# A change to a kernel

A Trainium2 kernel in Tile for eight cores. Each change is traced through the code before it is run; then its result is given, and at the end why.

## The inputs

From the reference program:

~~~python
kernel_name = 'mk_adj_resnorm_d4_adj_r2_96770b'
~~~

The reference program's inputs, by name, type and shape, before any split over the cores:

~~~text
x: bfloat16 [8, 1024, 256]
adj: bfloat16 [8, 1024, 1024]
L0_gnn_W: bfloat16 [256, 512]
L1_gnn_Wv: bfloat16 [256, 256]
L1_gnn_bv: bfloat16 [256]
L1_gnn_aw: bfloat16 [512, 1]
L1_gnn_ab: bfloat16 [1]
L1_gnn_Wk: bfloat16 [3, 256, 256]
L1_gnn_bk: bfloat16 [3, 256]
L2_gnn_W1: bfloat16 [256, 256]
L2_gnn_b1: bfloat16 [256]
L2_gnn_W2: bfloat16 [256, 256]
L2_gnn_b2: bfloat16 [256]
L2_gnn_W3: bfloat16 [256, 256]
L2_gnn_b3: bfloat16 [256]
L3_gnn_Wq: bfloat16 [256, 256]
L3_gnn_bq: bfloat16 [256]
L3_gnn_Wk: bfloat16 [256, 256]
L3_gnn_bk: bfloat16 [256]
L3_gnn_Wv: bfloat16 [256, 256]
L3_gnn_bv: bfloat16 [256]
L3_gnn_Wo: bfloat16 [256, 256]
L3_gnn_bo: bfloat16 [256]
~~~

## The kernel

This version passes the check below.

~~~python
from contextlib import ExitStack
from concourse import mybir, bass
from concourse.masks import make_identity
BF = mybir.dt.bfloat16
F32 = mybir.dt.float32
AF = mybir.ActivationFunctionType
ALU = mybir.AluOpType
N, F, NT, H, D = 1024, 256, 8, 8, 32
def input_shard_spec():
    ax = ("core_a", "core_b", "hbm")
    return {"x": (ax, None, None), "adj": (ax, None, None)}
def kernel(tc, ins, outs):
    nc = tc.nc
    out = outs[0]
    with tc.sbuf_pool(name="cst", bufs=1) as C, \
            tc.sbuf_pool(name="wrk", bufs=3) as W, \
            ExitStack() as ES:
        PG = ES.enter_context(tc.psum_pool(name="pg", bufs=1))
        def ps_s(dtype=F32):
            return PS.tile([128, 1024], dtype, name="pss", tag="S", bufs=2)
        def ps_t(shape, dtype=F32):
            return PS.tile(shape, dtype, name="pst", tag="T", bufs=3)
        def ps_o(shape, dtype=F32):
            return PS.tile(shape, dtype, name="pso", tag="O", bufs=1)
        MS = tc.manual_schedule(engines={mybir.EngineType.PE, mybir.EngineType.Activation, mybir.EngineType.DVE})
        MS.__enter__()
        A = C.tile([128, NT, N], BF, name="A")
        X0 = C.tile([128, NT, F], BF, name="X0", tag="X03")
        W0 = C.tile([128, 2, 512], BF, name="W0")
        xsrc = ins["x"][0].rearrange("(t p) f -> p t f", p=128)
        nc.sync.dma_start(out=X0[:, 0:4], in_=xsrc[:, 0:4])
        nc.scalar.dma_start(out=W0[:], in_=ins["L0_gnn_W"].rearrange("(t p) f -> p t f", p=128))
        nc.sync.dma_start(out=X0[:, 4:8], in_=xsrc[:, 4:8])
        for i in range(NT):
            nc.sync.dma_start(out=A[:, i, :], in_=ins["adj"][0, i * 128:(i + 1) * 128, :])
        WV1 = C.tile([128, 2, 256], BF, name="WV1")
        AWB = C.tile([128, 512], BF, name="AWB")
        BVB = C.tile([128, 256], BF, name="BVB")
        ABB = C.tile([128, 1], BF, name="ABB")
        WK = C.tile([128, 2, 3, 256], BF, name="WK")
        BKB = C.tile([128, 3, 256], BF, name="BKB")
        W2 = C.tile([128, 3, 2, 256], BF, name="W2")
        B3 = C.tile([128, 256], BF, name="B3")
        WQ = C.tile([128, 4, 2, 256], BF, name="WQ")
        BV3 = C.tile([128, 256], BF, name="BV3")
        BO3 = C.tile([128, 256], BF, name="BO3")
        BR = C.tile([8, 128], BF, name="BR")
        nc.sync.dma_start(out=WV1[:], in_=ins["L1_gnn_Wv"].rearrange("(t p) f -> p t f", p=128))
        nc.sync.dma_start(out=AWB[:], in_=ins["L1_gnn_aw"].rearrange("f o -> o f").broadcast_to([128, 512]))
        nc.sync.dma_start(out=BVB[:], in_=ins["L1_gnn_bv"].rearrange("(o f) -> o f", o=1).broadcast_to([128, 256]))
        nc.sync.dma_start(out=ABB[:], in_=ins["L1_gnn_ab"].rearrange("(o f) -> o f", o=1).broadcast_to([128, 1]))
        for k in range(3):
            nc.sync.dma_start(out=WK[:, :, k, :], in_=ins["L1_gnn_Wk"][k].rearrange("(t p) f -> p t f", p=128))
        for k in range(3):
            nc.sync.dma_start(out=BKB[:, k, :], in_=ins["L1_gnn_bk"][k:k + 1, :].broadcast_to([128, 256]))
        for k, nm in enumerate(["L2_gnn_W1", "L2_gnn_W2", "L2_gnn_W3"]):
            nc.sync.dma_start(out=W2[:, k], in_=ins[nm].rearrange("(t p) f -> p t f", p=128))
        for k, nm in enumerate(["L2_gnn_b1", "L2_gnn_b2", "L3_gnn_bq", "L3_gnn_bk"]):
            nc.sync.dma_start(out=BR[2 * k:2 * k + 2, :], in_=ins[nm].rearrange("(t p) -> t p", t=2))
        for k, nm in enumerate(["L3_gnn_Wq", "L3_gnn_Wk", "L3_gnn_Wv", "L3_gnn_Wo"]):
            nc.sync.dma_start(out=WQ[:, k], in_=ins[nm].rearrange("(t p) f -> p t f", p=128))
        for tl, nm in [(B3, "L2_gnn_b3"), (BV3, "L3_gnn_bv"), (BO3, "L3_gnn_bo")]:
            nc.sync.dma_start(out=tl[:], in_=ins[nm].rearrange("(o f) -> o f", o=1).broadcast_to([128, 256]))
        ONE = C.tile([128, 128], BF, name="ONE")
        nc.vector.memset(ONE[:], 1.0)
        ID = C.tile([128, 128], BF, name="ID")
        make_identity(nc, ID[:])
        MH = C.tile([128, 2], F32, name="MH")
        nc.gpsimd.memset(MH[:], -0.5)
        LNE = C.tile([128, 1], F32, name="LNE")
        nc.gpsimd.memset(LNE[:], -27.631021115928547)
        ONE7 = C.tile([128, 128], BF, name="ONE7")
        nc.gpsimd.memset(ONE7[:], 1.0 / 128)
        UU = C.tile([128, NT, 513], BF, name="UU")
        nc.gpsimd.memset(UU[:, :, 512:513], 1.0)
        ZX = C.tile([128, NT, 513], BF, name="ZX", tag="XWK")
        nc.gpsimd.memset(ZX[:, :, 512:513], 1.0)
        V = C.tile([128, NT, H, D + 1], BF, name="V")
        nc.gpsimd.memset(V[:, :, :, D:D + 1], 1.0)
        def copy(e, dst, src):
            if e == "v":
                nc.vector.tensor_copy(out=dst, in_=src)
            else:
                nc.scalar.copy(out=dst, in_=src)
        def stats(ys):
            n = len(ys)
            mv = W.tile([128, 2, 2], F32, name="mv")
            st = W.tile([128, 2, 6], F32, name="st")
            for a, y in enumerate(ys):
                nc.vector.bn_stats(out=st[:, a, :], in_=y)
            for a in range(n):
                nc.vector.bn_aggr(out=mv[:, a, :], in_=st[:, a, :])
            ve = W.tile([128, 2], F32, name="ve")
            rs = W.tile([128, 2], F32, name="rs")
            nc.gpsimd.tensor_scalar(out=ve[:, 0:n], in0=mv[:, 0:n, 1], scalar1=1e-5, scalar2=None, op0=ALU.add)
            nc.gpsimd.tensor_tensor(out=rs[:, 0:n], in0=ve[:, 0:n], in1=MH[:, 0:n], op=ALU.pow)
            return mv, rs
        def apply_v(dst, y, mv, rs, a):
            nc.vector.tensor_scalar(out=dst, in0=y, scalar1=mv[:, a, 0:1], scalar2=rs[:, a:a + 1], op0=ALU.subtract, op1=ALU.mult)
        def apply_a(Xd, t0, ys, mv, rs):
            n = len(ys)
            nb = W.tile([128, 2], F32, name="nb")
            nc.vector.scalar_tensor_tensor(out=nb[:, 0:n], in0=mv[:, 0:n, 0], scalar=-1.0, in1=rs[:, 0:n], op0=ALU.mult, op1=ALU.mult)
            for a in range(n):
                nc.scalar.activation(out=Xd[:, t0 + a, :], in_=ys[a], func=AF.Identity, bias=nb[:, a:a + 1], scale=rs[:, a:a + 1])
        def xT_tiles(xT, Xt, t0, n, e):
            pt = bank([128, 2, 256], BF)
            for a in range(n):
                for f in range(2):
                    nc.tensor.transpose(pt[:, f, a * 128:(a + 1) * 128], Xt[:, t0 + a, f * 128:(f + 1) * 128], ID[:])
            copy(e, xT[:, :, t0 * 128:(t0 + n) * 128], pt[:, :, 0:n * 128])
        PA, LN = {}, {}
        def bank(shape, dtype=F32):
            return PG.tile(shape, dtype, name="pg", tag="B", bufs=7)
        def agg(i, lhs, rhs, n, js=range(NT)):
            if i not in PA:
                PA[i] = bank([128, n])
            for j in js:
                nc.tensor.matmul(PA[i][:], lhsT=lhs[:, j, i * 128:(i + 1) * 128], rhs=rhs(j), start=(j == 0), stop=(j == NT - 1))
        def post_a(p, r, add, fast):
            LN[p] = t = W.tile([128, 2, 256], F32, name="y2")
            for a in range(2):
                i = 2 * p + a
                if fast:
                    nc.vector.scalar_tensor_tensor(out=t[:, a, :], in0=PA[i][:, 0:256], scalar=r[:, i:i + 1], in1=add[:, i, 0:256], op0=ALU.mult, op1=ALU.add)
                else:
                    nc.scalar.activation(out=t[:, a, :], in_=PA[i][:, 0:256], func=AF.Copy, scale=r[:, i:i + 1])
                    nc.gpsimd.tensor_tensor(out=t[:, a, :], in0=t[:, a, :], in1=add[:, i, 0:256], op=ALU.add)
        def post_b(p, Xres):
            t = LN[p]
            nc.vector.scalar_tensor_tensor(out=t[:], in0=t[:], scalar=0.0, in1=Xres[:, 2 * p:2 * p + 2, :], op0=ALU.max, op1=ALU.add)
            LN[p] = (t,) + stats([t[:, 0, :], t[:, 1, :]])
        def post_c(p, Xd, fast):
            t, mv, rs = LN[p]
            if fast:
                for a in range(2):
                    apply_v(Xd[:, 2 * p + a, :], t[:, a, :], mv, rs, a)
            else:
                apply_a(Xd, 2 * p, [t[:, 0, :], t[:, 1, :]], mv, rs)
        warm = PG.tile([128, 4, 128], F32, name="warm", tag="O", bufs=1)
        def heat(n):
            for _ in range(n):
                nc.tensor.matmul(warm[:], lhsT=ONE[:], rhs=ONE[:].unsqueeze(1).broadcast_to([128, 4, 128]), start=True, stop=True)
        heat(11)
        xT0 = C.tile([128, 2, N], BF, name="xT0", tag="xT", bufs=2)
        W0T = C.tile([128, 2, 2, 256], BF, name="W0T")
        AT = C.tile([128, NT, N], BF, name="AT")
        X1 = C.tile([128, NT, F], BF, name="X1", tag="ev2")
        xT1 = C.tile([128, 2, N], BF, name="xT1", tag="xT", bufs=2)
        def adj_t(i):
            pt = bank([128, NT, 128], BF)
            for j in range(NT):
                nc.tensor.transpose(pt[:, j, :], A[:, i, j * 128:(j + 1) * 128], ID[:])
            nc.vector.tensor_copy(out=AT[:, :, i * 128:(i + 1) * 128], in_=pt[:])
        for p in range(2):
            xT_tiles(xT0, X0, 2 * p, 2, "va"[p % 2])
        for f in range(2):
            pt = bank([128, 2, 256], BF)
            for q, hf in enumerate((0, 1)):
                for o in range(2):
                    nc.tensor.transpose(pt[:, q, o * 128:(o + 1) * 128], W0[:, o, hf * 256 + f * 128: hf * 256 + (f + 1) * 128], ID[:])
            copy("va"[f], W0T[:, f], pt[:])
        for p in range(2, 4):
            xT_tiles(xT0, X0, 2 * p, 2, "va"[p % 2])
        for t in range(NT):
            pu = bank([128, 2, 256])
            for f in range(2):
                nc.tensor.matmul(pu[:], lhsT=xT0[:, f, t * 128:(t + 1) * 128], rhs=W0T[:, f], start=(f == 0), stop=(f == 1))
            nc.scalar.copy(out=UU[:, t, 0:512], in_=pu[:].rearrange("p a f -> p (a f)"))
            adj_t(t)
        R0 = C.tile([128, NT], F32, name="R0")
        def recip0(p):
            for i in (2 * p, 2 * p + 1):
                nc.vector.tensor_scalar(out=R0[:, i:i + 1], in0=PA[i][:, 256:257], scalar1=1e-6, scalar2=None, op0=ALU.max)
            nc.vector.reciprocal(out=R0[:, 2 * p:2 * p + 2], in_=R0[:, 2 * p:2 * p + 2])
        WJI = C.tile([128, 2, 2], F32, name="WJI")
        CB = C.tile([128, 1], F32, name="CB")
        CB2 = C.tile([128, 2], F32, name="CB2")
        WJB = C.tile([128, 2, 2], BF, name="WJB")
        WIB = C.tile([128, 2, 128], BF, name="WIB")
        BKS = C.tile([128, 256], F32, name="BKS")
        def score_w():
            scr = W.tile([128, 256], F32, name="scr", bufs=1)
            for f in range(2):
                for k in range(2):
                    nc.vector.tensor_tensor_reduce(out=scr[:], in0=WV1[:, f, :], in1=AWB[:, k * 256:(k + 1) * 256],
                                                   op0=ALU.mult, op1=ALU.add, scale=1.0, scalar=0.0, accum_out=WJI[:, f, k:k + 1])
            for k in range(2):
                nc.vector.tensor_tensor_reduce(out=scr[:], in0=BVB[:], in1=AWB[:, k * 256:(k + 1) * 256],
                                               op0=ALU.mult, op1=ALU.add, scale=1.0, scalar=0.0, accum_out=CB2[:, k:k + 1])
            nc.vector.tensor_copy(out=WJB[:], in_=WJI[:])
            nc.vector.tensor_scalar(out=CB[:], in0=CB2[:, 0:1], scalar1=CB2[:, 1:2], scalar2=None, op0=ALU.add)
            for f in range(2):
                nc.vector.tensor_scalar(out=WIB[:, f, :], in0=ONE[:], scalar1=WJI[:, f, 1:2], scalar2=None, op0=ALU.mult)
            nc.vector.tensor_tensor(out=CB[:], in0=CB[:], in1=ABB[:], op=ALU.add)
            nc.gpsimd.tensor_tensor(out=BKS[:], in0=BKB[:, 0, :], in1=BKB[:, 1, :], op=ALU.add)
            nc.gpsimd.tensor_tensor(out=BKS[:], in0=BKS[:], in1=BKB[:, 2, :], op=ALU.add)
        SJ = C.tile([128, NT], F32, name="SJ")
        ESJ = C.tile([128, NT], F32, name="ESJ")
        EPS = C.tile([128, NT], F32, name="EPS")
        SI = {}
        AL = C.tile([128, NT, N], BF, name="AL", tag="AE")
        XW0 = C.tile([128, NT, 256], BF, name="XW0", tag="ev6")
        psj = PG.tile([128, NT, 2], F32, name="psj", tag="O", bufs=1)
        def sj(p):
            for t in (2 * p, 2 * p + 1):
                for f in range(2):
                    nc.tensor.matmul(psj[:, t, :], lhsT=xT1[:, f, t * 128:(t + 1) * 128], rhs=WJB[:, f, :], start=(f == 0), stop=(f == 1))
            q = slice(2 * p, 2 * p + 2)
            nc.vector.tensor_scalar(out=SJ[:, q], in0=psj[:, q, 0], scalar1=CB[:], scalar2=None, op0=ALU.add)
            nc.scalar.activation(out=ESJ[:, q], in_=SJ[:, q], func=AF.Exp, scale=0.2)
            nc.scalar.activation(out=EPS[:, q], in_=psj[:, q, 1], func=AF.Exp, bias=LNE[:], scale=-0.2)
        def si(hf):
            SI[hf] = ps = bank([128, 512])
            for f in range(2):
                nc.tensor.matmul(ps[:], lhsT=WIB[:, f, :], rhs=xT1[:, f, hf * 512:(hf + 1) * 512], start=(f == 0), stop=(f == 1))
        EX = {}
        def alpha_e(j, hf):
            EX[j, hf] = e = W.tile([128, N], BF, name="e", tag="bw", bufs=8)[:, 0:512]
            nc.scalar.activation(out=e, in_=SI[hf][:], func=AF.Exp, bias=SJ[:, j:j + 1], scale=0.8)
        def alpha_m(j, hf):
            cs = slice(hf * 512, (hf + 1) * 512)
            e = EX[j, hf]
            nc.vector.tensor_scalar(out=e, in0=e, scalar1=ESJ[:, j:j + 1], scalar2=None, op0=ALU.max)
            nc.vector.tensor_tensor(out=AL[:, j, cs], in0=e, in1=AT[:, j, cs], op=ALU.mult)
        def alpha(j, hf):
            alpha_e(j, hf)
            alpha_m(j, hf)
        def xw(j):
            pz = bank([128, 512])
            for f in range(2):
                nc.tensor.matmul(pz[:], lhsT=xT1[:, f, j * 128:(j + 1) * 128], rhs=WK[:, f, 1:3, :], start=(f == 0), stop=(f == 1))
            px = bank([128, 256])
            for f in range(2):
                nc.tensor.matmul(px[:], lhsT=xT1[:, f, j * 128:(j + 1) * 128], rhs=WK[:, f, 0, :], start=(f == 0), stop=(f == 1))
            nc.scalar.copy(out=ZX[:, j, 0:512], in_=pz[:])
            nc.vector.tensor_tensor(out=XW0[:, j, :], in0=px[:], in1=BKS[:], op=ALU.add)
        agg0 = lambda i: agg(i, AT, lambda j: UU[:, j, 256:513], 257)
        score_w()
        for p in range(4):
            agg0(2 * p)
            agg0(2 * p + 1)
        recip0(0)
        post_a(0, R0, UU, True)
        recip0(1)
        post_a(1, R0, UU, False)
        post_b(0, X0)
        recip0(2)
        post_a(2, R0, UU, False)
        post_c(0, X1, False)
        xT_tiles(xT1, X1, 0, 2, "a")
        post_b(1, X0)
        recip0(3)
        post_a(3, R0, UU, True)
        sj(0)
        xw(0)
        xw(1)
        post_c(1, X1, False)
        xT_tiles(xT1, X1, 2, 2, "a")
        post_b(3, X0)
        sj(1)
        si(0)
        post_b(2, X0)
        alpha(0, 0)
        alpha(1, 0)
        xw(2)
        xw(3)
        post_c(3, X1, True)
        xT_tiles(xT1, X1, 6, 2, "v")
        post_c(2, X1, False)
        xT_tiles(xT1, X1, 4, 2, "v")
        sj(3)
        sj(2)
        si(1)
        for j in range(2, 6):
            alpha(j, 0)
        xw(4)
        xw(5)
        alpha(6, 0)
        alpha(7, 0)
        xw(6)
        xw(7)
        RD = C.tile([128, NT], F32, name="RD")
        Y = C.tile([128, NT, 256], BF, name="Y", tag="ev0")
        PA.clear()
        def mid1(p):
            for i in (2 * p, 2 * p + 1):
                nc.vector.tensor_tensor(out=RD[:, i:i + 1], in0=PA[i][:, 256:257], in1=EPS[:, i:i + 1], op=ALU.add)
            nc.vector.reciprocal(out=RD[:, 2 * p:2 * p + 2], in_=RD[:, 2 * p:2 * p + 2])
            for i in (2 * p, 2 * p + 1):
                nc.vector.scalar_tensor_tensor(out=Y[:, i, :], in0=PA[i][:, 0:256], scalar=RD[:, i:i + 1], in1=ZX[:, i, 0:256], op0=ALU.mult, op1=ALU.add)
        z2 = lambda j: ZX[:, j, 256:513]
        agg1 = lambda i: agg(i, AL, z2, 257)
        agg1(0)
        agg1(1)
        for j in range(3):
            alpha(j, 1)
        agg1(2)
        agg1(3)
        mid1(0)
        for j in range(3, 8):
            alpha(j, 1)
        mid1(1)
        agg1(4)
        agg1(5)
        mid1(2)
        agg1(6)
        agg1(7)
        mid1(3)
        WQT = C.tile([128, 4, 2, 256], BF, name="WQT")
        for k in range(4):
            pt = bank([128, 2, 256], BF)
            for f in range(2):
                for o in range(2):
                    nc.tensor.transpose(pt[:, f, o * 128:(o + 1) * 128], WQ[:, k, o, f * 128:(f + 1) * 128], ID[:])
            nc.scalar.copy(out=WQT[:, k], in_=pt[:])
        pb = bank([128, 8], BF)
        nc.tensor.transpose(pb[:], BR[:], ID[0:8, 0:8])
        BT = C.tile([128, 8], F32, name="BT")
        nc.scalar.copy(out=BT[:], in_=pb[:])
        BTS = C.tile([128, 2], F32, name="BTS")
        nc.vector.tensor_scalar(out=BTS[:], in0=BT[:, 4:6], scalar1=2.0 * (D ** -0.5), scalar2=None, op0=ALU.mult)
        X2 = C.tile([128, NT, F], BF, name="X2", tag="ev1")
        xT2 = C.tile([128, 2, N], BF, name="xT2", tag="xT", bufs=2)
        SP = [C.tile([128, NT, 256], BF, name=f"sp{k}", tag=("ev3", "ev4", "ev3")[k]) for k in range(2)]
        def support(hT, k, p):
            ps = bank([128, 2, 256])
            for a in range(2):
                t = 2 * p + a
                for f in range(2):
                    nc.tensor.matmul(ps[:, a, :], lhsT=hT[:, f, t * 128:(t + 1) * 128], rhs=W2[:, k, f, :], start=(f == 0), stop=(f == 1))
            copy("av"[p % 2], SP[k][:, 2 * p:2 * p + 2, :], ps[:])
        PA.clear()
        yr = lambda j: Y[:, j, :]
        for i in range(4):
            agg(i, AL, yr, 256, range(6))
        for i in range(4):
            agg(i, AL, yr, 256, range(6, 8))
        for i in range(4, 8):
            agg(i, AL, yr, 256)
        post_a(0, RD, XW0, True)
        post_a(1, RD, XW0, False)
        post_b(0, X1)
        post_a(2, RD, XW0, False)
        post_c(0, X2, False)
        xT_tiles(xT2, X2, 0, 2, "a")
        support(xT2, 0, 0)
        post_b(1, X1)
        post_c(1, X2, False)
        xT_tiles(xT2, X2, 2, 2, "a")
        support(xT2, 0, 1)
        post_a(3, RD, XW0, True)
        post_b(3, X1)
        post_b(2, X1)
        PH = {}
        def hid(k, nh, hb, ms):
            if (k, nh, hb) not in PH:
                PH[k, nh, hb] = bank([128, 512])
            for m in ms:
                nc.tensor.matmul(PH[k, nh, hb][:], lhsT=SP[k][:, m, hb * 128:(hb + 1) * 128], rhs=AT[:, m, nh * 512:(nh + 1) * 512],
                                 start=(m == 0), stop=(m == NT - 1))
        def act(k, nh, hb):
            dst = HT[k][:, hb, nh * 512:(nh + 1) * 512]
            src = PH[k, nh, hb][:]
            b = BT[:, 2 * k + hb:2 * k + hb + 1]
            if hb == 0:
                nc.vector.tensor_scalar(out=dst, in0=src, scalar1=b, scalar2=0.0, op0=ALU.add, op1=ALU.max)
            else:
                nc.scalar.activation(out=dst, in_=src, func=AF.Relu, bias=b, scale=1.0)
        HT = {}
        R = range
        for nh in R(2):
            for hb in R(2):
                hid(0, nh, hb, R(4))
        post_c(3, X2, True)
        xT_tiles(xT2, X2, 6, 2, "a")
        post_c(2, X2, False)
        xT_tiles(xT2, X2, 4, 2, "v")
        support(xT2, 0, 3)
        support(xT2, 0, 2)
        HT[0] = C.tile([128, 2, N], BF, name="hT0", tag="xT", bufs=2)
        for nh in R(2):
            for hb in R(2):
                hid(0, nh, hb, R(4, 8))
                act(0, nh, hb)
        support(HT[0], 1, 0)
        support(HT[0], 1, 1)
        support(HT[0], 1, 2)
        support(HT[0], 1, 3)
        SP.append(C.tile([128, NT, 256], BF, name="sp2", tag="ev3"))
        HT[1] = C.tile([128, 2, N], BF, name="hT1", tag="xT", bufs=2)
        for hb in R(2):
            hid(1, 0, hb, R(4))
        for hb in R(2):
            hid(1, 0, hb, R(4, 8))
            act(1, 0, hb)
        hid(1, 1, 0, R(8))
        act(1, 1, 0)
        hid(1, 1, 1, R(4))
        support(HT[1], 2, 0)
        support(HT[1], 2, 1)
        hid(1, 1, 1, R(4, 8))
        act(1, 1, 1)
        X3 = C.tile([128, NT, F], BF, name="X3", tag="X03")
        xT3 = C.tile([128, 2, N], BF, name="xT3", tag="xT", bufs=2)
        PA.clear()
        for i in R(NT):
            nc.gpsimd.tensor_tensor(out=X2[:, i, :], in0=X2[:, i, :], in1=B3[:], op=ALU.add)
        def agg2(i, js):
            if i not in PA:
                PA[i] = bank([128, 256])
            if 0 in js:
                nc.tensor.matmul(PA[i][:], lhsT=ID[:], rhs=X2[:, i, :], start=True, stop=False)
            for j in js:
                nc.tensor.matmul(PA[i][:], lhsT=AT[:, j, i * 128:(i + 1) * 128], rhs=SP[2][:, j, :], start=False, stop=(j == NT - 1))
        def pa2(i):
            return PA[i][:]
        def post2(*ts):
            LN[ts[0], 2] = stats([pa2(t) for t in ts])
        def apply2(*ts):
            mv, rs = LN[ts[0], 2]
            for a, t in enumerate(ts):
                apply_v(X3[:, t, :], pa2(t), mv, rs, a)
        agg2(0, R(4)), agg2(1, R(4))
        support(HT[1], 2, 2)
        support(HT[1], 2, 3)
        agg2(2, R(4)), agg2(3, R(4))
        agg2(0, R(4, 8)), agg2(1, R(4, 8))
        post2(0, 1)
        agg2(2, R(4, 8)), agg2(3, R(4, 8))
        post2(2, 3)
        apply2(0, 1)
        agg2(4, R(8)), agg2(5, R(8))
        apply2(2, 3)
        post2(4, 5)
        xT_tiles(xT3, X3, 0, 2, "a")
        agg2(6, R(8))
        agg2(7, R(8))
        apply2(4, 5)
        post2(6)
        post2(7)
        xT_tiles(xT3, X3, 2, 2, "a")
        QT = C.tile([128, 2, N], BF, name="QT")
        KT = C.tile([128, 2, N], BF, name="KT")
        SC = 2.0 * (D ** -0.5)
        KT2 = C.tile([64, H, 512], BF, name="KT2", tag="XWK")
        QT2 = C.tile([64, H, N], BF, name="QT2", tag="AE")
        OH = C.tile([128, 4, 128], BF, name="OH")
        ohc = C.tile([128, 4], F32, name="ohc")
        nc.gpsimd.tensor_tensor(out=ohc[:], in0=ID[:, 64:68], in1=ID[:, 96:100], op=ALU.add)
        for h in range(4):
            nc.gpsimd.tensor_scalar(out=OH[:, h, :], in0=ONE[:], scalar1=ohc[:, h:h + 1], scalar2=None, op0=ALU.mult)
        PQ = [bank]
        def proj(k, ob, nh, e):
            p = PQ[0]([128, 512])
            cs = slice(nh * 512, (nh + 1) * 512)
            for f in range(2):
                nc.tensor.matmul(p[:], lhsT=WQT[:, k, f, ob * 128:(ob + 1) * 128], rhs=xT3[:, f, cs], start=(f == 0), stop=(f == 1))
            if e == "a":
                nc.scalar.activation(out=(QT, KT)[k][:, ob, cs], in_=p[:], func=AF.Identity,
                                     bias=BTS[:, ob:ob + 1] if k == 0 else BT[:, 6 + ob:7 + ob], scale=SC if k == 0 else 1.0)
            else:
                nc.vector.tensor_scalar(out=(QT, KT)[k][:, ob, cs], in0=p[:], scalar1=BT[:, 4 + 2 * k + ob:5 + 2 * k + ob],
                                        scalar2=SC if k == 0 else 1.0, op0=ALU.add, op1=ALU.mult)
        def vproj(t):
            p = PQ[0]([128, 256])
            for f in range(2):
                nc.tensor.matmul(p[:], lhsT=xT3[:, f, t * 128:(t + 1) * 128], rhs=WQT[:, 2, f, :], start=(f == 0), stop=False)
            nc.tensor.matmul(p[:], lhsT=ONE7[:], rhs=BV3[:], start=False, stop=True)
            copy("a", V[:, t, :, 0:D], p[:].rearrange("p (h d) -> p h d", h=H))
        def dup_k(a):
            for c in range(2):
                nc.sync.dma_start(out=KT2[32 * c:32 * c + 32].rearrange("p (g a) n -> p g a n", a=4)[:, :, a, :], in_=KT[32 * a:32 * a + 32, :, c * 512:(c + 1) * 512])
        def dup_q(a, nh):
            for c in range(2):
                nc.sync.dma_start(out=QT2[32 * c:32 * c + 32, :, nh * 512:(nh + 1) * 512].rearrange("p (g a) n -> p g a n", a=4)[:, :, a, :],
                                  in_=QT[32 * a:32 * a + 32, :, nh * 512:(nh + 1) * 512])
        proj(1, 0, 0, "a")
        proj(0, 0, 0, "a")
        vproj(0)
        proj(1, 1, 0, "a")
        xT_tiles(xT3, X3, 4, 2, "a")
        proj(0, 1, 0, "a")
        vproj(1)
        apply2(6)
        apply2(7)
        vproj(2)
        vproj(3)
        vproj(4)
        xT_tiles(xT3, X3, 6, 2, "a")
        proj(1, 0, 1, "a")
        proj(1, 1, 1, "a")
        vproj(5)
        ES.close()
        PS = ES.enter_context(tc.psum_pool(name="ps", bufs=1, reuse_waits="tile"))
        PQ[0] = lambda shape: PS.tile(shape, F32, name="pst", tag="T", bufs=3)
        OB = ps_o([128, 512])
        NU = NT * H
        NG = NU // 4
        DLY = 6
        SM, MG, MT, PO, PTS, CX, CT, YS, LNS, MB, TT, RZ = {}, {}, {}, {}, {}, {}, {}, {}, {}, {}, {}, {}
        for k in range(3):
            MB[k] = C.tile([128, 128], BF, name=f"mb{k}")
            nc.gpsimd.memset(MB[k][:], 0.0)
        EV = [C.tile([128, 8, F], BF, name=f"ev{i}", tag=f"ev{i}") for i in range(NT)]
        MN = [C.tile([128, F], BF, name=f"mn{i}") for i in range(NT)]
        with tc.collective(replica_groups=[list(range(8))], shared_outs=[e[:] for e in EV], sems=8) as cc:
            def qk(u):
                i, h = divmod(u, H)
                S = ps_s()
                SM[u] = S
                for c in range(2):
                    if i == 0:
                        b = 32 * (h % 4)
                        nc.tensor.matmul(S[:, c * 512:(c + 1) * 512], lhsT=QT[b:b + 32, h // 4, 0:128], rhs=KT[b:b + 32, h // 4, c * 512:(c + 1) * 512], start=True, stop=True)
                    else:
                        nc.tensor.matmul(S[:, c * 512:(c + 1) * 512], lhsT=QT2[32 * c:32 * c + 32, h, i * 128:(i + 1) * 128],
                                         rhs=KT2[32 * c:32 * c + 32, h, :], start=True, stop=True)
            def direct(u):
                return u // 4 == NG - 1
            def ttr(u):
                i, h = divmod(u, H)
                S = SM[u]
                g = u // 4
                if u % 4 == 0:
                    MG[g] = W.tile([128, 4], F32, name="mg", bufs=3)
                sm = W.tile([128, N], BF, name="sm", tag="bw", bufs=8)
                m = MG[g][:, u % 4:u % 4 + 1]
                nc.vector.tensor_tensor_reduce(out=sm[:], in0=S[:], in1=A[:, i, :], op0=ALU.mult, op1=ALU.max, scale=1.0, scalar=-3.0e38, accum_out=m)
                SM[u] = sm
                if direct(u):
                    nc.vector.tensor_scalar(out=sm[:], in0=sm[:], scalar1=m, scalar2=None, op0=ALU.subtract)
                elif u % 4 == 3:
                    mb = MB[g % 3]
                    nc.gpsimd.tensor_scalar(out=mb[:].rearrange("p (c k) -> p c k", c=4)[:, 2:4, 0:4], in0=MG[g][:].unsqueeze(1).broadcast_to([128, 2, 4]),
                                            scalar1=-1.0, scalar2=None, op0=ALU.mult)
            def mtrans(g):
                pt = OB[:, 264:328].bitcast(BF)
                nc.tensor.transpose(pt, MB[g % 3][:], ID[:])
                mt = W.tile([128, 128], BF, name="mt", bufs=2)
                nc.scalar.copy(out=mt[64:128, :], in_=pt[64:128, :])
                MT[g] = mt
            def shift(u, c, start):
                g, h = divmod(u, 4)
                p0 = 64 + 32 * c
                nc.tensor.matmul(TT[u, c][:], lhsT=OH[p0:p0 + 32, h, :], rhs=MT[g][p0:p0 + 32, :].unsqueeze(1).broadcast_to([32, 4, 128]), start=start, stop=not start)
            def tr(u, c, start, stop):
                for k in range(4):
                    kt = 4 * c + k
                    nc.tensor.matmul(TT[u, c][:, k, :], lhsT=SM[u][:, kt * 128:(kt + 1) * 128], rhs=ID[:], start=start and k == 0, stop=stop and k == 3)
            def ex(u, c):
                if c == 0:
                    PTS[u] = W.tile([128, NT, 128], BF, name="PT", bufs=3)
                nc.scalar.activation(out=PTS[u][:, 4 * c:4 * c + 4, :], in_=TT[u, c][:], func=AF.Exp)
            def av(u):
                i, h = divmod(u, H)
                if h == 0:
                    PO[i] = OB[:, 0:264].rearrange("p (h d) -> p h d", h=H)
                for kt in range(NT):
                    nc.tensor.matmul(PO[i][:, h, :], lhsT=PTS[u][:, kt, :], rhs=V[:, kt, h, :], start=(kt == 0), stop=(kt == NT - 1))
            def fin_r(i):
                RZ[i] = W.tile([128, H], F32, name="rz", bufs=2)
                nc.vector.reciprocal(out=RZ[i][:], in_=PO[i][:, :, D])
            def fin_a(i):
                CX[i] = cx = W.tile([128, H, D], BF, name="cx", bufs=2)
                rb = RZ[i][:].unsqueeze(2).broadcast_to([128, H, D])
                if i == NT - 1:
                    nc.vector.tensor_tensor(out=cx[:], in0=PO[i][:, :, 0:D], in1=rb, op=ALU.mult)
                else:
                    cz = W.tile([128, H, D], F32, name="cz", bufs=1)
                    nc.scalar.copy(out=cz[:], in_=PO[i][:, :, 0:D])
                    nc.gpsimd.tensor_tensor(out=cx[:], in0=cz[:], in1=rb, op=ALU.mult)
            def fin_b(i):
                cxf = CX[i][:].rearrange("p h d -> p (h d)")
                pc = OB[:, 328:456].bitcast(BF).rearrange("p (f n) -> p f n", f=2)
                for f in range(2):
                    nc.tensor.transpose(pc[:, f, :], cxf[:, f * 128:(f + 1) * 128], ID[:])
                CT[i] = cT = W.tile([128, 2, 128], BF, name="cT", bufs=2)
                copy("v" if i == NT - 1 else "a", cT[:], pc)
            def fin_c_half(i, hf):
                pp = OB[:, 264:392]
                for f in range(2):
                    nc.tensor.matmul(pp, lhsT=CT[i][:, f, :], rhs=WQT[:, 3, f, hf * 128:(hf + 1) * 128], start=(f == 0), stop=(f == 1))
                if hf == 0:
                    YS[i] = W.tile([128, 256], F32, name="y", bufs=2)
                yh = YS[i][:, hf * 128:(hf + 1) * 128]
                nc.scalar.copy(out=yh, in_=pp)
                nc.gpsimd.tensor_tensor(out=yh, in0=yh, in1=X3[:, i, hf * 128:(hf + 1) * 128], op=ALU.add)
            def fin_s(i):
                y = YS[i]
                st = W.tile([128, 6], F32, name="st1")
                mv = W.tile([128, 2], F32, name="mv1")
                ve = W.tile([128, 1], F32, name="ve1")
                rs = W.tile([128, 1], F32, name="rs1")
                nc.vector.bn_stats(out=st[:], in_=y[:])
                nc.vector.bn_aggr(out=mv[:], in_=st[:])
                nc.gpsimd.tensor_scalar(out=ve[:], in0=mv[:, 1:2], scalar1=1e-5, scalar2=None, op0=ALU.add)
                nc.gpsimd.tensor_tensor(out=rs[:], in0=ve[:], in1=MH[:, 0:1], op=ALU.pow)
                nb = None
                if i < NT - 1:
                    nb = W.tile([128, 1], F32, name="nb1")
                    nc.gpsimd.tensor_scalar(out=nb[:], in0=mv[:, 0:1], scalar1=rs[:], scalar2=-1.0, op0=ALU.mult, op1=ALU.mult)
                LNS[i] = (y, mv, rs, nb)
            def fin_d(i):
                y, mv, rs, nb = LNS[i]
                if i == NT - 1:
                    nc.vector.tensor_scalar(out=MN[i][:], in0=y[:], scalar1=mv[:, 0:1], scalar2=rs[:], op0=ALU.subtract, op1=ALU.mult)
                else:
                    nc.scalar.activation(out=MN[i][:], in_=y[:], func=AF.Identity, bias=nb[:], scale=rs[:])
                cc.remote_dma_broadcast_einops(EV[i][:], MN[i][:], remote_sem=cc.sems[i], repeat="R p f -> S p R f")
                cc.wait_inc(cc.sems[i], 16, acquire=[EV[i][:]])
                nc.sync.dma_start(out=out[:, i * 128:(i + 1) * 128, :].rearrange("r p f -> p r f"), in_=EV[i][:])
            ramp = {                    2: [lambda: vproj(6), lambda: vproj(7)],
                    3: [lambda: proj(0, 0, 1, "a")],
                    4: [lambda: proj(0, 1, 1, "a")]}
            for s in range(NU + DLY + 12):
                u = s - DLY
                w = u - 2
                has = 0 <= u < NU
                t = (s - 8) // 8 - 1
                if 0 <= t < NT - 1:
                    if s % 8 == 0:
                        fin_a(t)
                    elif s % 8 == 2:
                        fin_b(t)
                    elif s % 8 == 3:
                        fin_c_half(t, 0)
                    elif s % 8 == 4:
                        fin_c_half(t, 1)
                if s % 4 == 1 and 0 <= (s - 5) // 4 < NG - 1:
                    mtrans((s - 5) // 4)
                if s < NU:
                    qk(s)
                    ttr(s)
                if has:
                    TT[u, 0] = ps_t([128, 4, 128])
                    if not direct(u):
                        shift(u, 0, True)
                if 0 <= u - 1 < NU:
                    if not direct(u - 1):
                        shift(u - 1, 1, False)
                    ex(u - 1, 1)
                if has:
                    tr(u, 0, direct(u), True)
                    ex(u, 0)
                    TT[u, 1] = ps_t([128, 4, 128])
                    tr(u, 1, True, direct(u))
                if s in ramp:
                    for f in ramp[s]:
                        f()
                if s == 1:
                    for a in range(4):
                        dup_k(a)
                        dup_q(a, 0)
                if s == 5:
                    for a in range(4):
                        dup_q(a, 1)
                if 2 <= s < 2 + NT:
                    i = s - 2
                    nc.gpsimd.tensor_tensor(out=X3[:, i, :], in0=X3[:, i, :], in1=BO3[:], op=ALU.add)
                if 0 <= t < NT - 1:
                    if s % 8 == 5:
                        fin_s(t)
                    elif s % 8 == 6:
                        fin_d(t)
                if 0 <= w < NU:
                    av(w)
                    if w % 8 == 7:
                        fin_r(w // 8)
                if w == NU - 2:
                    YS[NT - 1] = ps_t([128, 256])
                    nc.tensor.matmul(YS[NT - 1][:], lhsT=ID[:], rhs=X3[:, NT - 1, :], start=True, stop=False)
                if w == NU - 1:
                    fin_a(NT - 1)
                    fin_b(NT - 1)
                    for f in range(2):
                        nc.tensor.matmul(YS[NT - 1][:], lhsT=CT[NT - 1][:, f, :], rhs=WQT[:, 3, f, :], start=False, stop=(f == 1))
                    fin_s(NT - 1)
                    fin_d(NT - 1)
        MS.__exit__(None, None, None)
~~~

## The check

Each version is built for the chip and then run in the instruction-level simulator with its race detector on. The run must end, and the outputs must be finite and agree with the reference within bounds. A version can fail by a data race, a semaphore race, a deadlock, NaN or inf, wrong values, a read of memory that it has not written, or a refusal by the build. The simulator fills memory that was never written with NaN and refuses most reads of bytes that still belong to an earlier tile. Tile gives a tile its slot at its first write; tiles of one tag take their slots in the order in which the code first writes them, while other ready work may be reordered; a deadlock over slots is found when the kernel is built.

## Change 1, to the kernel above

~~~diff
--- before.py
+++ after.py
@@ -22,8 +22,6 @@
             return PS.tile(shape, dtype, name="pst", tag="T", bufs=3)
         def ps_o(shape, dtype=F32):
             return PS.tile(shape, dtype, name="pso", tag="O", bufs=1)
-        MS = tc.manual_schedule(engines={mybir.EngineType.PE, mybir.EngineType.Activation, mybir.EngineType.DVE})
-        MS.__enter__()
         A = C.tile([128, NT, N], BF, name="A")
         X0 = C.tile([128, NT, F], BF, name="X0", tag="X03")
         W0 = C.tile([128, 2, 512], BF, name="W0")
@@ -31,8 +29,6 @@
         nc.sync.dma_start(out=X0[:, 0:4], in_=xsrc[:, 0:4])
         nc.scalar.dma_start(out=W0[:], in_=ins["L0_gnn_W"].rearrange("(t p) f -> p t f", p=128))
         nc.sync.dma_start(out=X0[:, 4:8], in_=xsrc[:, 4:8])
-        for i in range(NT):
-            nc.sync.dma_start(out=A[:, i, :], in_=ins["adj"][0, i * 128:(i + 1) * 128, :])
         WV1 = C.tile([128, 2, 256], BF, name="WV1")
         AWB = C.tile([128, 512], BF, name="AWB")
         BVB = C.tile([128, 256], BF, name="BVB")
@@ -49,6 +45,8 @@
         nc.sync.dma_start(out=AWB[:], in_=ins["L1_gnn_aw"].rearrange("f o -> o f").broadcast_to([128, 512]))
         nc.sync.dma_start(out=BVB[:], in_=ins["L1_gnn_bv"].rearrange("(o f) -> o f", o=1).broadcast_to([128, 256]))
         nc.sync.dma_start(out=ABB[:], in_=ins["L1_gnn_ab"].rearrange("(o f) -> o f", o=1).broadcast_to([128, 1]))
+        for i in range(NT):
+            nc.sync.dma_start(out=A[:, i, :], in_=ins["adj"][0, i * 128:(i + 1) * 128, :])
         for k in range(3):
             nc.sync.dma_start(out=WK[:, :, k, :], in_=ins["L1_gnn_Wk"][k].rearrange("(t p) f -> p t f", p=128))
         for k in range(3):
@@ -137,10 +135,10 @@
                     apply_v(Xd[:, 2 * p + a, :], t[:, a, :], mv, rs, a)
             else:
                 apply_a(Xd, 2 * p, [t[:, 0, :], t[:, 1, :]], mv, rs)
-        warm = PG.tile([128, 4, 128], F32, name="warm", tag="O", bufs=1)
         def heat(n):
+            w = bank([128, 512])
             for _ in range(n):
-                nc.tensor.matmul(warm[:], lhsT=ONE[:], rhs=ONE[:].unsqueeze(1).broadcast_to([128, 4, 128]), start=True, stop=True)
+                nc.tensor.matmul(w[:], lhsT=ONE[:], rhs=ONE[:].unsqueeze(1).broadcast_to([128, 4, 128]), start=True, stop=True)
         heat(11)
         xT0 = C.tile([128, 2, N], BF, name="xT0", tag="xT", bufs=2)
         W0T = C.tile([128, 2, 2, 256], BF, name="W0T")
@@ -151,7 +149,7 @@
             pt = bank([128, NT, 128], BF)
             for j in range(NT):
                 nc.tensor.transpose(pt[:, j, :], A[:, i, j * 128:(j + 1) * 128], ID[:])
-            nc.vector.tensor_copy(out=AT[:, :, i * 128:(i + 1) * 128], in_=pt[:])
+            copy("vvavvavv"[i], AT[:, :, i * 128:(i + 1) * 128], pt[:])
         for p in range(2):
             xT_tiles(xT0, X0, 2 * p, 2, "va"[p % 2])
         for f in range(2):
@@ -440,6 +438,8 @@
         post2(6)
         post2(7)
         xT_tiles(xT3, X3, 2, 2, "a")
+        MS = tc.manual_schedule(engines={mybir.EngineType.PE, mybir.EngineType.Activation, mybir.EngineType.DVE})
+        MS.__enter__()
         QT = C.tile([128, 2, N], BF, name="QT")
         KT = C.tile([128, 2, N], BF, name="KT")
         SC = 2.0 * (D ** -0.5)
@@ -487,10 +487,13 @@
         vproj(2)
         vproj(3)
         vproj(4)
+        heat(7)
         xT_tiles(xT3, X3, 6, 2, "a")
+        heat(3)
         proj(1, 0, 1, "a")
         proj(1, 1, 1, "a")
         vproj(5)
+        heat(2)
         ES.close()
         PS = ES.enter_context(tc.psum_pool(name="ps", bufs=1, reuse_waits="tile"))
         PQ[0] = lambda shape: PS.tile(shape, F32, name="pst", tag="T", bufs=3)
@@ -610,9 +613,15 @@
                 cc.remote_dma_broadcast_einops(EV[i][:], MN[i][:], remote_sem=cc.sems[i], repeat="R p f -> S p R f")
                 cc.wait_inc(cc.sems[i], 16, acquire=[EV[i][:]])
                 nc.sync.dma_start(out=out[:, i * 128:(i + 1) * 128, :].rearrange("r p f -> p r f"), in_=EV[i][:])
-            ramp = {                    2: [lambda: vproj(6), lambda: vproj(7)],
-                    3: [lambda: proj(0, 0, 1, "a")],
-                    4: [lambda: proj(0, 1, 1, "a")]}
+            def hot(n):
+                w = ps_t([128, 512])
+                for _ in range(n):
+                    nc.tensor.matmul(w[:], lhsT=ONE7[:], rhs=AT[:, 0, 0:512], start=True, stop=True)
+            ramp = {1: [lambda: vproj(6), lambda: vproj(7), lambda: hot(1)],
+                    2: [lambda: proj(0, 0, 1, "a"), lambda: hot(1)],
+                    3: [lambda: proj(0, 1, 1, "a"), lambda: hot(1)],
+                    4: [lambda: hot(3)],
+                    5: [lambda: hot(2)]}
             for s in range(NU + DLY + 12):
                 u = s - DLY
                 w = u - 2
~~~

### Trace

1. Hunks in diff order.
   - `MS = tc.manual_schedule(...)` and its `__enter__()` leave the top.
   - The eight `A[:, i, :]` loads move below the `ABB` load. The queue is still `nc.sync`, with the same slices.
   - `warm` (PSUM tag O) goes. `heat` now takes `w = bank([128, 512])`, tag B, bufs=7.
   - The `adj_t` evacuation becomes `copy("vvavvavv"[i], ...)`. Tiles 2 and 5 go to ScalarE.
   - `MS.__enter__()` reappears after `xT_tiles(xT3, X3, 2, 2, "a")`.
   - `heat(7)`, `heat(3)` and `heat(2)` are added before `ES.close()`.
   - `hot(n)` is new, on tag T (bufs=3) with operands `ONE7` and `AT`. `ramp` moves each `vproj`/`proj` group one step earlier and adds `hot` at steps 1 to 5.

2. Names. `heat` calls `bank`, which is defined above it (before `agg`), and `heat(11)` runs after both definitions. `hot` calls `ps_t`, which reads `PS`; that is assigned before the step loop. `MS` is bound before `MS.__exit__`. `ONE7` is memset and `AT` is written by `adj_t`, both long before step 1. No read lacks a writer.

3. Shapes. `w[:]` is [128,512] while the moving operand is [128,4,128]. Is a 2-D output with a 3-D moving operand accepted? `xw` already does this: `pz = bank([128, 512])` against `rhs=WK[:, f, 1:3, :]`, which is [128,2,256]. Both come to 512 elements per partition. The step-0 broadcast is the one the old `heat` used. 512 fp32 columns are 2 KiB, one bank, as the Trainium skill's PSUM page requires. `hot` uses a plain [128,512] bf16 slice. Operands are bf16 in SBUF and the output fp32 in PSUM, so both are legal.

4. PSUM space. PG has 7 banks for B and 1 for O, where `psj` remains as the sole tile. PS has S at 2 x 4 KiB = 4 banks, T at 3 and O at 1, a total of 8. Neither pool grows, and SBUF is unchanged.

5. Load order. `adj_t(i)` transposes `A[:, i, ...]`, and `ttr` reads A much later. Tile tracks both against the loads. The moved DMAs write disjoint rows and nothing else writes A, so only timing changes.

6. ScalarE copies in `adj_t`. For i=2 the output is `AT[:, :, 256:384]` and the source is a bf16 [128,8,128] tile of 2 KiB. ScalarE may read PSUM in any dtype. Each i writes its own columns, and the readers `agg`, `alpha_m`, `hid`, `agg2` and `hot` depend on both engines through the tile. The index string has 8 letters for i = 0..7. Closed.

7. Slots of tag B in the region now scheduled by Tile. Eight aggregates meet seven slots: `PA[7]` waits for `PA[0]` to be released by `post_a(0)`, which stands later in the code. `post_a(0)` needs `PA[0]`, `PA[1]`, `recip0(0)` and `UU`, none of which needs `PA[7]`. First writes within the tag keep code order, so `PA[7]` cannot be overtaken by a later B tile, and VectorE work is free to run. Next come `pt` for `xT1` and the `pz`/`px` pairs, as `post_a(1..3)` free banks 2 to 7.
   In the middle, `SI[1]` holds one bank while `agg1(0..3)` hold four. The `alpha(j, 1)` work needs only `SI[1]`, `SJ`, `ESJ` and `AT`, so it proceeds and `mid1` frees pairs. In `hid`, four banks stay open while `pt` and support tiles cycle through three. No wait needs a later tile of the tag.

8. Other tags in that region. `y2` has 3 slots: the fourth writer, `post_a(3)`, needs `post_c(0)`, which precedes it. Tag `xT` has 2: `xT2` needs `xT0`, last read in the `UU` loop; `hT0` needs `xT1`, last read in `xw(7)`; `hT1` needs `xT2`, read by `support(xT2, ...)`; `xT3` needs `hT0`, read by `support(HT[0], 1, ...)`. `mv` has 3: `post2(6)` needs `apply2(0, 1)` and `post2(7)` needs `apply2(2, 3)`, both earlier. All point backwards.

9. Can free scheduling spoil accumulation where two groups share a bank? `psj` holds eight groups of two columns, and `support` holds two groups of 256. A start clears the bits of the whole bank (PSUM page), so `psj` t=0 f=0, then t=1 f=0, then t=0 f=1 would lose a partial sum. Both f matmuls of a t become ready together: `xT1` for the pair comes from a single `copy` covering both f, and `WJB` from one copy. In `support`, f=0 and f=1 share `hT` and one DMA of `W2[:, k]`; for `HT[0]` the two halves come from `act` on different engines.
   A same-engine pair in one tensor's bank is kept in queue order by Tile's bank tracking, and code order is the priority. Adjacent issue is therefore what the lines favour. Whether a reordering inside the bank is excluded outright is not printed, and a small doubt stays.

10. Mid-kernel entry into the manual order. From `QT` on, PE, Activation and DVE follow the code. `proj(1, 0, 0, "a")` reads `xT3[:, f, 0:512]`, filled by the two `xT_tiles` calls before entry. `apply2(6)` needs `post2(6)`, also before entry. No earlier instruction needs a later one except slot releases: `post2(7)` needs only `apply2(2, 3)`, before entry. The B tiles of `proj` need banks of `agg2` tiles 0 to 5, whose last readers `apply2(0, 1)`, `apply2(2, 3)` and `apply2(4, 5)` all precede the entry.

11. `heat(7)`, `heat(3)`, `heat(2)`. Each takes one B bank, written by PE alone and never read. `PA[6]` and `PA[7]` are released by `apply2(6)` and `apply2(7)`, which precede `heat(7)` on DVE. The `vproj` banks are released by ScalarE copies that need only earlier PE work. A previous reader of the bank is ordered by the slot release. After `heat(2)`, `ES.close()` hands the banks to PS with `reuse_waits="tile"`, which covers `w` like any other PG tile.

12. `ramp`, first trips. At s=1, after `qk(1)` and `ttr(1)`, tag T gets `vproj(6)`, `vproj(7)` and `hot(1)`, three slots. s=2 takes `proj(0, 0, 1)`, which reuses `vproj(6)`'s slot after its ScalarE copy, then `hot(1)`. s=3 is the same with `proj(0, 1, 1)`; s=4 and s=5 take one `hot` each. At s=6 `TT[0, 0]` and `TT[0, 1]` begin. `hot` tiles have no reader and are released by PE alone. ScalarE's copies depend on earlier PE matmuls only, so no cycle arises.
    Data: `vproj(6)` and `vproj(7)` read `xT3` columns 768:1024, written by `xT_tiles(xT3, X3, 6, 2, "a")` before the loop. `proj(0, ob, 1)` fills `QT` columns 512:1024 by s=3, and `dup_q(a, 1)` reads them at s=5. `dup_q(a, 0)` at s=1 reads columns 0:512, already projected. `V` tiles 6 and 7 are needed first by `av(0)` at s=8.
    Last trips: no `ramp` key exceeds 5, so the tail and the collective waits are as before.

13. Does `AT` survive to step 5? It has its own tag, and no later tile names it; `QT2` takes tag `AE` (`AL`) and `KT2` takes `XWK` (`ZX`). `hot` reads live bytes.

14. Weighing. The added matmuls write banks that nobody reads, and the moved projections come after their inputs and before their readers. The riskiest new access is tag T at step 1, closed by `copy("a", V[:, t, :, 0:D], ...)`, which releases `vproj`'s slot without later PE work. The remaining doubt is the freely scheduled first region with groups sharing a bank (step 9). The forecast is a pass.

Verdict before the run: it passes the check (chance of passing: 82 in 100).

### Result

The version passed the check.

## Why change 1 passed

A near version deadlocked:

~~~text
concourse.bass_interp.DeadlockException: Deadlock detected!
Tile psj_349 (needed by I-496, InstMatmult from kernel.py::206) is waiting for a slot of tag 'O' of pool 'pg' (bufs=1); all of that tag's slots are held by warm_172.
If the tiles on a line above must be live at the same time, raise bufs= for their tag or give some of them another tag.
Core 0, ins I-497, InstMatmult from kernel.py::206 deadlocked waiting for instruction I-496, InstMatmult from kernel.py::206 to start in instruction I-497
Core 0, ins I-498, InstMatmult from kernel.py::206 deadlocked waiting for instruction I-497, InstMatmult from kernel.py::206 to start in instruction I-498
[cut]
~~~

From that version to this one:

~~~diff
--- before.py
+++ after.py
@@ -136,8 +136,8 @@
             else:
                 apply_a(Xd, 2 * p, [t[:, 0, :], t[:, 1, :]], mv, rs)
-        warm = PG.tile([128, 4, 128], F32, name="warm", tag="O", bufs=1)
         def heat(n):
+            w = bank([128, 512])
             for _ in range(n):
-                nc.tensor.matmul(warm[:], lhsT=ONE[:], rhs=ONE[:].unsqueeze(1).broadcast_to([128, 4, 128]), start=True, stop=True)
+                nc.tensor.matmul(w[:], lhsT=ONE[:], rhs=ONE[:].unsqueeze(1).broadcast_to([128, 4, 128]), start=True, stop=True)
         heat(11)
         xT0 = C.tile([128, 2, N], BF, name="xT0", tag="xT", bufs=2)
~~~

The place most likely to break was the single PSUM slot of tag O in pool `pg`. `psj` is declared with `tag="O", bufs=1`, and it is first written by the matmuls in `sj`.

In the near version, `warm` was also a tag O tile. Its `heat` closure wrote `warm[:]`, both at `heat(11)` and at the added `heat(7)`, `heat(3)` and `heat(2)` after `vproj(4)`. The last use of `warm` therefore came long after `sj(0)`. The message says it directly: `psj_349` waits for a slot of tag O, and `warm_172` holds it. `warm` cannot be released before those later heats. They stand after `xT3`, whose chain runs back through `sj`, and in the manual order they come behind it. That closes the cycle.

This version has `w = bank([128, 512])` inside `heat`, so each call makes a fresh tag B tile that is dead when the call ends, and `psj` has tag O to itself. In the kernel before the change, `warm` was safe because its only use was `heat(11)`, ahead of every `sj`.

The message shows the wait and the tile that holds the slot; that the slot frees only after its tile's last access is Tile's release rule, which waits for every accessor of the tile. The deadlock was found in the near version only.

The trace in hindsight. Step 4 ("`psj` remains as the sole tile") and step 11 ("Each takes one B bank") decide it. They hold the cause, though the trace never said what a shared `warm` with late heats would do.



Step 9 rested on a guess about Tile's ordering inside a bank; the pass settles that doubt for this build in the simulator, not for the chip.

To carry over. When a warm-up helper that writes a one-slot PSUM tile gains later calls, check whether another tile of that tag is first written between the old and the new last use.
